# First version of a fused GroupNorm, 1x1 and depthwise convolution, channel attention and residual kernel in raw Bass with hand-placed semaphores

A Trainium2 kernel in raw Bass, reviewed for correctness before it was run.

## The reference

~~~python
import numpy as np
import jax
import jax.numpy as jnp
def _softmax(x, axis=-1):
    return jax.nn.softmax(x, axis=axis)
def _gelu(x):
    return jax.nn.gelu(x, approximate=True)
def _silu(x):
    return jax.nn.silu(x)
def _sigmoid(x):
    return jax.nn.sigmoid(x)
def _layernorm(x, axis=-1, eps=1e-5):
    m = jnp.mean(x, axis=axis, keepdims=True)
    v = jnp.var(x, axis=axis, keepdims=True)
    return (x - m) / jnp.sqrt(v + eps)
def _scatter_add(tgt, idx, src, axis=0):
    return tgt.at[idx].add(src)
def _segment_sum(src, seg, n):
    return jax.ops.segment_sum(src, seg, n)
kernel_name = 'mk_conv_preact_d1_conv_nchw192_9b1ea6'
def setup_inputs(seed: int = 0):
    np.random.seed(seed)
    _w = jnp.asarray
    def _rec_inputs():
        import jax
        import jax.numpy as jnp
        _gk = jax.random.key(seed)
        x = -0.0002221 + 1 * jax.random.normal(jax.random.fold_in(_gk, 1), (2, 192, 256, 256), jnp.float32)
        return x
    x = _rec_inputs()
    def _L0_conv_setup():
        import jax, jax.numpy as jnp
        import numpy as np
        DIM = 192
        HEADS = 8
        EPS = 1e-12
        def _l2norm(t):
            n = jnp.sqrt(jnp.sum(t * t, axis=-1, keepdims=True))
            return t / jnp.maximum(n, EPS)
        key = jax.random.key(seed)
        k1, k2, k3, k4 = jax.random.split(key, 4)
        b, c, h, w = (2, DIM, 256, 256)
        x = jax.random.normal(k1, (b, c, h, w), dtype=jnp.float32)
        qkv_w = jax.random.normal(k2, (3 * c, c), dtype=jnp.float32) * (1.0 / np.sqrt(c))
        dw_w = jax.random.normal(k3, (3 * c, 1, 3, 3), dtype=jnp.float32) * (1.0 / 3.0)
        proj_w = jax.random.normal(k4, (c, c), dtype=jnp.float32) * (1.0 / np.sqrt(c))
        temperature = jnp.ones((HEADS, 1, 1), dtype=jnp.float32)
        return {'x': x, 'qkv_w': qkv_w, 'dw_w': dw_w, 'proj_w': proj_w, 'temperature': temperature}
    _L0_conv_all = _L0_conv_setup()
    _L0_conv_in = {k: v for k, v in _L0_conv_all.items() if k in ('qkv_w', 'dw_w', 'proj_w', 'temperature', )}
    del _L0_conv_all
    return {
        "x": x,
        "L0_conv_qkv_w": _L0_conv_in["qkv_w"],
        "L0_conv_dw_w": _L0_conv_in["dw_w"],
        "L0_conv_proj_w": _L0_conv_in["proj_w"],
        "L0_conv_temperature": _L0_conv_in["temperature"],
    }
def reference(x, L0_conv_qkv_w, L0_conv_dw_w, L0_conv_proj_w, L0_conv_temperature):
    import jax
    import jax.numpy as jnp
    def _L0_conv_ref(x, qkv_w, dw_w, proj_w, temperature):
        import jax, jax.numpy as jnp
        import numpy as np
        DIM = 192
        HEADS = 8
        EPS = 1e-12
        def _l2norm(t):
            n = jnp.sqrt(jnp.sum(t * t, axis=-1, keepdims=True))
            return t / jnp.maximum(n, EPS)
        b, c, h, w = x.shape
        qkv = jnp.einsum('oc,bchw->bohw', qkv_w, x)
        qkv = jax.lax.conv_general_dilated(qkv, dw_w, window_strides=(1, 1), padding='SAME', feature_group_count=3 * c, dimension_numbers=('NCHW', 'OIHW', 'NCHW'))
        q, k, v = jnp.split(qkv, 3, axis=1)
        q = q.reshape(b, HEADS, c, -1)
        k = k.reshape(b, HEADS, c, -1)
        v = v.reshape(b, HEADS, c, -1)
        q = _l2norm(q)
        k = _l2norm(k)
        attn = jnp.einsum('bhcn,bhdn->bhcd', q, k) * temperature
        attn = jax.nn.softmax(attn, axis=-1)
        out = jnp.einsum('bhcd,bhdn->bhcn', attn, v)
        out = out.reshape(b, c, h, w)
        out = jnp.einsum('oc,bchw->bohw', proj_w, out)
        return out
    def _gn(v, G=32, eps=1e-5):
        B_, C_, H_, W_ = v.shape
        g = v.reshape(B_, G, C_ // G, H_, W_)
        m = jnp.mean(g, axis=(2, 3, 4), keepdims=True)
        s = jnp.var(g, axis=(2, 3, 4), keepdims=True)
        return ((g - m) / jnp.sqrt(s + eps)).reshape(v.shape)
    def _ln_c(v, eps=1e-6):
        m = jnp.mean(v, axis=1, keepdims=True)
        s = jnp.var(v, axis=1, keepdims=True)
        return (v - m) / jnp.sqrt(s + eps)
    def _ln_t(v, eps=1e-5):
        m = jnp.mean(v, axis=-1, keepdims=True)
        s = jnp.var(v, axis=-1, keepdims=True)
        return (v - m) / jnp.sqrt(s + eps)
    def _to_tokens(v):
        B_, C_, H_, W_ = v.shape
        return v.reshape(B_, C_, H_ * W_).transpose(0, 2, 1)
    def _from_tokens(t, like):
        B_, C_, H_, W_ = like.shape
        return t.transpose(0, 2, 1).reshape(B_, C_, H_, W_)
    x = x + _L0_conv_ref(_gn(x), L0_conv_qkv_w, L0_conv_dw_w, L0_conv_proj_w, L0_conv_temperature)
    return x
_drawn_inputs = setup_inputs
def setup_inputs(seed=0):
    import zlib
    import numpy as np
    out = dict(_drawn_inputs(seed))
    spreads = {'L0_conv_temperature': (1.0, 0.2)}
    factors = {}
    for name, (base, spread) in spreads.items():
        noise = np.random.default_rng([zlib.crc32(name.encode()), seed]).standard_normal(out[name].shape)
        drawn = base * np.exp(spread * noise) if base else spread * noise
        out[name] = jnp.asarray(drawn.astype(out[name].dtype))
    for name, factor in factors.items():
        out[name] = (out[name] * factor).astype(out[name].dtype)
    return out
~~~

## The kernel

A first version; none has passed the check yet.

The kernel normalises x per group, then streams each batch twice through a two-slot row ring. Pass one builds q and k one row per chunk, accumulates the 192x192 score matrices and the squared norms of all eight heads, and turns them into transposed softmax weights. Pass two rebuilds v, applies attention and projection, and adds the residual. All five engines run concurrently under explicit semaphores, with hardware loops over the middle steps and separate DMA semaphores for ring slots.

~~~python
from contextlib import ExitStack
import concourse.bass as bass
from concourse import mybir
ALU = mybir.AluOpType
ACT = mybir.ActivationFunctionType
F32 = mybir.dt.float32
BF16 = mybir.dt.bfloat16
AX_X = mybir.AxisListType.X
P = 128
BATCH, C, H, W = 2, 192, 256, 256
HEADS, HC = 8, 24
CHUNKS = 8
RPC = H // CHUNKS
HALF = CHUNKS // 2
REST = C - P
L = HC * CHUNKS
LP = L // 2
SETS, STEPS = RPC + 2, RPC
PAD = W + 2
GROUPS = 32
GN_EPS, NORM_EPS = 1e-5, 1e-12
GN_CHUNK = 4096
GN_CHUNKS = C * H * W // P // GN_CHUNK
BN = 512
TAPS = [(dy, dx) for dy in range(3) for dx in range(3)]
BANK = 512
DMA = 16
CONSTS = 11
def conv_preact_kernel(nc, x, w_qkv_t, dw, proj_t, temperature, ident_in, group_avg_in, group_sel_in, out):
    inv_norms = nc.dram_tensor("inv_norms", [2 * C, CHUNKS], F32).ap()
    v_rows = nc.dram_tensor("v_rows", [2, C, CHUNKS, W], F32).ap()
    x_sets = x.rearrange("b c (s r) w -> b c s r w", s=CHUNKS)
    out_sets = out.rearrange("b c (s r) w -> b c s r w", s=CHUNKS)
    x_flat = x.rearrange("b c h w -> b (c h w)").rearrange("b (p k n) -> b p k n", p=P, n=GN_CHUNK)
    with ExitStack() as ctx:
        nc.disable_value_cache = True
        ctx.enter_context(nc.allow_non_contiguous_dma("norms of a few KB are permuted"))
        def sb(name, shape, dt=F32):
            return ctx.enter_context(nc.sbuf_tensor(name, shape, dt))
        def sem(name):
            return ctx.enter_context(nc.semaphore(name))
        w_main = sb("w_main", [P, 3 * C])
        w_rest = sb("w_rest", [P, 3 * C])
        taps = sb("taps", [P, 5, 9])
        proj_main = sb("proj_main", [P, C])
        proj_rest_mem = sb("proj_rest", [P, C])
        proj_rest = proj_rest_mem[REST:P, :]
        ident = sb("ident", [P, P])
        group_avg = sb("group_avg", [P, P])
        group_sel = sb("group_sel", [P, 2, P])
        temp = sb("temp", [LP, HEADS])
        zeros = sb("zeros", [P, W])
        gn = sb("gn", [P, 16])
        gn_scale = sb("gn_scale", [P, 2])
        gn_bias = sb("gn_bias", [P, 2])
        sumsq = sb("sumsq", [P, 3, CHUNKS])
        sq_step = sb("sq_step", [P, 2, 3, CHUNKS])
        nrm = sb("nrm", [P, 4, 3, CHUNKS])
        row_scale = sb("row_scale", [LP, HEADS, 2])
        soft = sb("soft", [LP, 4, HEADS, 2])
        attn_t = sb("attn_t", [LP, 2, HEADS, L])
        x_ring = sb("x_ring", [P, 2, 12, W])
        scores_mem = sb("scores_mem", [P, HEADS * 2 * L])
        u_mem = sb("u_mem", [P, 4 * 3 * CHUNKS * PAD])
        conv_mem = sb("conv_mem", [P, 2 * CHUNKS * W])
        qk_mem = sb("qk_mem", [P, CHUNKS * 2 * 2 * C])
        junk = sb("junk", [P, CHUNKS, W], BF16)
        gn_in = [conv_mem[:, :], qk_mem[:, 0:GN_CHUNK]]
        bn = qk_mem[:, GN_CHUNK:GN_CHUNK + GN_CHUNKS * (GN_CHUNK // BN) * 6].rearrange("p (k s) -> p k s", s=6)
        scores = scores_mem[0:LP, :].rearrange("p (h n) -> p h n", h=HEADS)
        u1 = u_mem[:, :].rearrange("p (m q s w) -> p m q s w", m=3, q=4, s=CHUNKS)
        conv1 = conv_mem[:, :].rearrange("p (q s w) -> p q s w", q=2, s=CHUNKS)
        qk_t = qk_mem[:, :].rearrange("p (x c s) -> p x c s", x=2, s=CHUNKS)
        logits = qk_mem[0:LP, 0:HEADS * 2 * L].rearrange("p (h g n) -> p h g n", h=HEADS, g=2)
        k_scale = conv_mem[0:LP, 0:HEADS * L].rearrange("p (h n) -> p h n", h=HEADS)
        t0, t1 = 4 * CHUNKS * PAD, 6 * CHUNKS * PAD
        u2_main = u1[:, 0]
        u2_rest = u_mem[:, t0:t1].rearrange("p (q s w) -> p q s w", q=4, s=HALF)
        o = t1
        resid = u_mem[:, o:o + 2 * 12 * W].rearrange("p (q s w) -> p q s w", q=2, s=12)
        o += 2 * 12 * W
        ao_main = u_mem[:, o:o + CHUNKS * W].rearrange("p (s w) -> p s w", s=CHUNKS)
        o += CHUNKS * W
        ao_rest = u_mem[REST:P, o:o + CHUNKS * W].rearrange("p (s w) -> p s w", s=CHUNKS)
        o += CHUNKS * W
        assert o <= 12 * CHUNKS * PAD
        v_main = conv1
        v_rest = qk_mem[:, 0:2 * HALF * W].rearrange("p (q s w) -> p q s w", q=2, s=HALF)
        o = 2 * HALF * W
        v_in = qk_mem[0:LP, o:o + 2 * HEADS * W].rearrange("p (h w) -> p h w", h=2 * HEADS)
        o_t = scores_mem[:, :].rearrange("p (x c s) -> p x c s", x=2, s=CHUNKS)
        psum = ctx.enter_context(nc.psum_tensor("psum", [P, 8, BANK], F32))
        consts_loaded = sem("consts_loaded")
        zeroed = sem("zeroed")
        gn_loaded = [sem("gn_loaded0"), sem("gn_loaded1")]
        gn_read = sem("gn_read")
        gn_dve = sem("gn_dve")
        gn_pe = sem("gn_pe")
        gn_act = sem("gn_act")
        gn_step, soft_step = sem("gn_step"), sem("soft_step")
        sums_zeroed = sem("sums_zeroed")
        x1_loaded = [sem("x1_loaded0"), sem("x1_loaded1")]
        x1_normed = sem("x1_normed")
        u1_ready, u1_evac = sem("u1_ready"), sem("u1_evac")
        mac1, conv1_done = sem("mac1"), sem("conv1_done")
        qkt_ready, qkt_evac = sem("qkt_ready"), sem("qkt_evac")
        squared, sq_added = sem("squared"), sem("sq_added")
        scores_ready, scores_added = sem("scores_ready"), sem("scores_added")
        soft_act, soft_dve, soft_pe, soft_dma = sem("soft_act"), sem("soft_dve"), sem("soft_pe"), sem("soft_dma")
        attn_t_evac = sem("attn_t_evac")
        x2_loaded = [sem("x2_loaded0"), sem("x2_loaded1")]
        x2_normed = sem("x2_normed")
        u2_ready, u2_evac = sem("u2_ready"), sem("u2_evac")
        mac2, conv2_done = sem("mac2"), sem("conv2_done")
        v_stored = [sem("v_stored0"), sem("v_stored1")]
        v_loaded = sem("v_loaded")
        ot_ready, ot_evac = sem("ot_ready"), sem("ot_evac")
        ao_ready, ao_evac = sem("ao_ready"), sem("ao_evac")
        proj_ready, resid_done = sem("proj_ready"), sem("resid_done")
        resid_loaded = [sem("resid_loaded0"), sem("resid_loaded1")]
        out_stored = [sem("out_stored0"), sem("out_stored1")]
        block = ctx.enter_context(nc.Block())
        def walk(eng, body):
            for c in range(2, 6):
                body(0, c)
            with eng.Fori(1, STEPS // 4 - 1) as i:
                for c in range(2, 6):
                    body(i, c)
            for c in range(2, 6):
                body(STEPS // 4 - 1, c)
        def first(i, c, t):
            return isinstance(i, int) and 4 * i + c < t
        def at(i, c):
            return 4 * i + c if isinstance(i, int) else None
        def move(i, c, by):
            return i, c + by
        @block.sync
        def _(sp):
            sp.dma_start(w_main[:, :], w_qkv_t[0:P, :]).then_inc(consts_loaded, DMA)
            for half in range(2):
                rows = slice(REST * half, REST * (half + 1))
                sp.dma_start(w_rest[rows, :], w_qkv_t[P:C, :]).then_inc(consts_loaded, DMA)
                sp.dma_start(taps[rows, 4, :], dw[2 * C + P:3 * C, :]).then_inc(consts_loaded, DMA)
            sp.dma_start(taps[:, 0:4, :], dw[0:4 * P, :].rearrange("(m p) k -> p m k", p=P)).then_inc(consts_loaded, DMA)
            sp.dma_start(proj_main[:, :], proj_t[0:P, :]).then_inc(consts_loaded, DMA)
            sp.dma_start(proj_rest, proj_t[P:C, :]).then_inc(consts_loaded, DMA)
            sp.dma_start(ident[:, :], ident_in[:, :]).then_inc(consts_loaded, DMA)
            sp.dma_start(group_avg[:, :], group_avg_in[:, :]).then_inc(consts_loaded, DMA)
            sp.dma_start(group_sel[:, :, :], group_sel_in[:, :, :]).then_inc(consts_loaded, DMA)
            sp.dma_start(temp[:, :], temperature[:, :].partition_broadcast(LP)).then_inc(consts_loaded, DMA)
            def load_set(b, i, c, loaded):
                t, q = at(i, c), c % 2
                sp.wait_ge(consts_loaded, CONSTS * DMA)
                lo, hi = (1 if t == 0 else 0), (CHUNKS - 1 if t == SETS - 1 else CHUNKS)
                if t == 0:
                    row = lambda c0, c1, s0, s1: x_sets[b, c0:c1, s0 - 1:s1 - 1, RPC - 1, :]
                elif t == SETS - 1:
                    row = lambda c0, c1, s0, s1: x_sets[b, c0:c1, s0 + 1:s1 + 1, 0, :]
                else:
                    row = lambda c0, c1, s0, s1: x_sets[b, c0:c1, s0:s1, 4 * i + c - 1, :]
                sp.dma_start(x_ring[:, q, lo:hi, :], row(0, P, lo, hi)).then_inc(loaded[q], DMA)
                sp.dma_start(x_ring[0:REST, q, 8 + lo:12, :], row(P, C, lo, HALF)).then_inc(loaded[q], DMA)
                sp.dma_start(x_ring[REST:P, q, 8:hi + 4, :], row(P, C, HALF, hi)).then_inc(loaded[q], DMA)
            with sp.Fori(0, BATCH) as b:
                def gn_load(k, q):
                    sp.wait_ge(consts_loaded, CONSTS * DMA)
                    sp.dma_start(gn_in[q], x_flat[b, :, k, :]).then_inc(gn_loaded[q], DMA)
                gn_load(0, 0)
                gn_load(1, 1)
                with sp.Fori(1, GN_CHUNKS // 2) as i:
                    for q in range(2):
                        sp.wait_ge(gn_read, b * GN_CHUNKS + 2 * i + q - 1)
                        gn_load(2 * i + q, q)
                load_set(b, 0, 0, x1_loaded)
                load_set(b, 0, 1, x1_loaded)
                def step1(i, c):
                    sp.wait_ge(u1_ready, 6 * (SETS * b + 4 * i + c - 1))
                    load_set(b, i, c, x1_loaded)
                walk(sp, step1)
                sp.wait_ge(soft_dve, 5 * b + 1)
                sp.dma_start(inv_norms.rearrange("(m p) s -> p m s", p=P), nrm[:, 3]).then_inc(soft_dma, DMA)
                sp.wait_ge(soft_dma, DMA * (3 * b + 1))
                q_norms = inv_norms[0:C, :].rearrange("c s -> (c s)").rearrange("(h g p) -> p h g", g=2, p=LP)
                sp.dma_start(row_scale[:, :, :], q_norms).then_inc(soft_dma, DMA)
                k_norms = inv_norms[C:2 * C, :].rearrange("(o c) s -> o (c s)", o=1)
                sp.dma_start(conv_mem[0:LP, 0:HEADS * L], k_norms.partition_broadcast(LP)).then_inc(soft_dma, DMA)
                def load_resid(i, c):
                    q = c % 2
                    r = 4 * i + c - 2
                    sp.wait_ge(consts_loaded, CONSTS * DMA)
                    sp.dma_start(resid[:, q, 0:8, :], x_sets[b, 0:P, :, r, :]).then_inc(resid_loaded[q], DMA)
                    sp.dma_start(resid[0:REST, q, 8:12, :], x_sets[b, P:C, 0:HALF, r, :]).then_inc(resid_loaded[q], DMA)
                    sp.dma_start(resid[REST:P, q, 8:12, :], x_sets[b, P:C, HALF:CHUNKS, r, :]).then_inc(resid_loaded[q], DMA)
                def store_v(i, c):
                    q = c % 2
                    sp.wait_ge(conv2_done, 2 * (STEPS * b + 4 * i + c - 1))
                    sp.dma_start(v_rows[q, 0:P], v_main[:, q]).then_inc(v_stored[q], DMA)
                    sp.dma_start(v_rows[q, P:C, 0:HALF], v_rest[0:REST, q]).then_inc(v_stored[q], DMA)
                    sp.dma_start(v_rows[q, P:C, HALF:CHUNKS], v_rest[REST:P, q]).then_inc(v_stored[q], DMA)
                def load_v(i, c):
                    q = c % 2
                    sp.wait_ge(v_stored[q], 3 * DMA * (STEPS // 2 * b + 2 * i + (c - 2) // 2 + 1))
                    if not first(i, c, 3):
                        sp.wait_ge(ot_ready, 8 * (STEPS * b + 4 * i + c - 2))
                    sp.dma_start(v_in, v_rows[q].rearrange("c s w -> (c s) w").rearrange("(h p) w -> p h w", p=LP)).then_inc(v_loaded, DMA)
                def store_out(i, c):
                    q, r = c % 2, 4 * i + c - 2
                    sp.wait_ge(resid_done, 6 * (STEPS * b + r + 1))
                    sp.wait_ge(consts_loaded, CONSTS * DMA)
                    sp.dma_start(out_sets[b, 0:P, :, r, :], resid[:, q, 0:8, :]).then_inc(out_stored[q], DMA)
                    sp.dma_start(out_sets[b, P:C, 0:HALF, r, :], resid[0:REST, q, 8:12, :]).then_inc(out_stored[q], DMA)
                    sp.dma_start(out_sets[b, P:C, HALF:CHUNKS, r, :], resid[REST:P, q, 8:12, :]).then_inc(out_stored[q], DMA)
                load_set(b, 0, 0, x2_loaded)
                load_set(b, 0, 1, x2_loaded)
                load_resid(0, 2)
                load_resid(0, 3)
                def step2(i, c):
                    sp.wait_ge(u2_ready, 6 * (SETS * b + 4 * i + c - 1))
                    load_set(b, i, c, x2_loaded)
                    if not first(i, c, 3):
                        store_v(*move(i, c, -1))
                        load_v(*move(i, c, -1))
                    if not first(i, c, 5):
                        j, d = move(i, c, -3)
                        store_out(j, d)
                        sp.wait_ge(out_stored[d % 2], 3 * DMA * (STEPS // 2 * b + 2 * j + (d - 2) // 2 + 1))
                        load_resid(j, d + 2)
                walk(sp, step2)
                last = STEPS // 4 - 1
                store_v(last, 5)
                load_v(last, 5)
                store_out(last, 3)
                sp.wait_ge(out_stored[1], 3 * DMA * (STEPS // 2 * b + 2 * last + 1))
                load_resid(last, 5)
                store_out(last, 4)
                store_out(last, 5)
                for q in range(2):
                    sp.wait_ge(out_stored[q], 3 * DMA * STEPS // 2 * (b + 1))
        @block.tensor
        def _(pe):
            pe.wait_ge(consts_loaded, CONSTS * DMA)
            def x_tile(q, s, n):
                half, l = s // HALF, s % HALF
                rows = slice(REST * half, REST * (half + 1))
                return x_ring[:, q, s:s + n, :], rows, x_ring[rows, q, 8 + l:8 + l + n, :]
            def first_conv1(b, i, c):
                T = SETS * b + 4 * i + c
                pe.wait_ge(x1_normed, T + 1)
                for m in range(3):
                    for half in range(2):
                        g = 2 * m + half
                        if not (first(i, c, 1) and g < 2):
                            pe.wait_ge(u1_evac, 6 * T + g - 1)
                        for j in range(2):
                            x0, rows, x1 = x_tile(c % 2, HALF * half + 2 * j, 2)
                            bank = psum[:, 2 * half + j, :]
                            pe.matmul(bank, w_main[:, P * m:P * (m + 1)], x0, start=True, stop=False)
                            mm = pe.matmul(bank, w_rest[rows, P * m:P * (m + 1)], x1, start=False, stop=True)
                        mm.then_inc(u1_ready, 1)
            def transpose_qk(b, i, c, m):
                n = 3 * (STEPS * b + 4 * i + c - 2) + m
                pe.wait_ge(conv1_done, n + 1)
                for j in range(4):
                    if not (first(i, c, 3) and m == 0 and j < 2):
                        pe.wait_ge(qkt_evac, 4 * n + j - 1)
                    for a in range(4):
                        mm = pe.transpose(psum[:, 4 + j % 2, P * a:P * (a + 1)],
                                          conv1[:, (c + m) % 2, HALF * (j % 2) + a, P * (j // 2):P * (j // 2 + 1)], ident[:, :])
                    mm.then_inc(qkt_ready, 1)
            def head_rows(xh, c0):
                return qk_t[:, xh, c0:c0 + HC, :].rearrange("p j s -> p (j s)")
            def make_scores(b, i, c):
                n = STEPS * b + 4 * i + c - 2
                pe.wait_ge(qkt_evac, 12 * (n + 1))
                for h in range(HEADS):
                    if not (first(i, c, 3) and h < 2):
                        pe.wait_ge(scores_added, 8 * n + h - 1)
                    for g in range(2):
                        for xh in range(2):
                            mm = pe.matmul(psum[0:LP, 6 + h % 2, L * g:L * (g + 1)],
                                           head_rows(xh, HC * h)[:, LP * g:LP * (g + 1)],
                                           head_rows(xh, C + HC * h), start=xh == 0, stop=xh == 1)
                    mm.then_inc(scores_ready, 1)
            def first_conv2(b, i, c):
                T = SETS * b + 4 * i + c
                pe.wait_ge(x2_normed, T + 1)
                for g in range(6):
                    if not (first(i, c, 1) and g < 2):
                        pe.wait_ge(u2_evac, 6 * T + g - 1)
                    if g < 4:
                        x0, rows, x1 = x_tile(c % 2, 2 * g, 2)
                        bank = psum[:, g % 2, :]
                        pe.matmul(bank, w_main[:, 2 * C:2 * C + P], x0, start=True, stop=False)
                        mm = pe.matmul(bank, w_rest[rows, 2 * C:2 * C + P], x1, start=False, stop=True)
                    else:
                        for half in range(2):
                            x0, rows, x1 = x_tile(c % 2, HALF * half + 2 * (g - 4), 2)
                            bank = psum[REST * half:REST * (half + 1), g % 2, :]
                            pe.matmul(bank, w_main[:, 2 * C + P:3 * C], x0, start=True, stop=False)
                            mm = pe.matmul(bank, w_rest[rows, 2 * C + P:3 * C], x1, start=False, stop=True)
                    mm.then_inc(u2_ready, 1)
            def attend(b, i, c):
                n = STEPS * b + 4 * i + c - 2
                pe.wait_ge(v_loaded, DMA * (n + 1))
                for k in range(8):
                    if not (first(i, c, 3) and k < 2):
                        pe.wait_ge(ot_evac, 8 * n + k - 1)
                    xh, h0 = k // 4, 2 * (k % 4)
                    for h in range(h0, h0 + 2):
                        for g in range(2):
                            mm = pe.matmul(psum[:, 2 + k % 2, L * (h - h0):L * (h - h0 + 1)],
                                           v_in[:, 2 * h + g, P * xh:P * (xh + 1)], attn_t[:, g, h, :], start=g == 0, stop=g == 1)
                    mm.then_inc(ot_ready, 1)
                pe.wait_ge(ot_evac, 8 * (n + 1))
                for k in range(8):
                    if not (first(i, c, 3) and k < 2):
                        pe.wait_ge(ao_evac, 8 * n + k - 1)
                    s, c0, c1 = 2 * (k // 2), REST * (k % 2), P + REST * (k % 2)
                    for a in range(4):
                        mm = pe.transpose(psum[:, 4 + k % 2, P * a:P * (a + 1)],
                                          o_t[:, a % 2, c0:c1, s + a // 2], ident[:, :])
                    mm.then_inc(ao_ready, 1)
            def project(b, i, c):
                n = STEPS * b + 4 * i + c - 2
                pe.wait_ge(ao_evac, 8 * (n + 1))
                for g in range(6):
                    if not (first(i, c, 3) and g < 2):
                        pe.wait_ge(resid_done, 6 * n + g - 1)
                    for half in ([0] if g < 4 else [0, 1]):
                        s = 2 * g if g < 4 else HALF * half + 2 * (g - 4)
                        rows, cols = (slice(0, P), slice(0, P)) if g < 4 else (
                            slice(REST * half, REST * (half + 1)), slice(P, C))
                        bank = psum[rows, 6 + g % 2, :]
                        pe.matmul(bank, proj_main[:, cols], ao_main[:, s:s + 2, :], start=True, stop=False)
                        mm = pe.matmul(bank, proj_rest[:, cols], ao_rest[:, s:s + 2, :], start=False, stop=True)
                    mm.then_inc(proj_ready, 1)
            with pe.Fori(0, BATCH) as b:
                pe.wait_ge(gn_dve, 5 * b + 1)
                pe.matmul(psum[:, 0, 0:2], group_avg[:, :], gn[:, 0:2], start=True, stop=True).then_inc(gn_pe, 1)
                pe.wait_ge(gn_dve, 5 * b + 2)
                pe.matmul(psum[:, 1, 0:2], group_sel[:, 0, :], gn[:, 4:6], start=True, stop=True)
                pe.matmul(psum[:, 1, 2:4], group_sel[:, 1, :], gn[:, 4:6], start=True, stop=True).then_inc(gn_pe, 1)
                for c in range(3):
                    first_conv1(b, 0, c)
                def step1(i, c):
                    if at(i, c) != SETS - 1:
                        first_conv1(b, *move(i, c, 1))
                    for m in range(3):
                        transpose_qk(b, i, c, m)
                    make_scores(b, i, c)
                walk(pe, step1)
                pe.wait_ge(soft_dve, 5 * b + 5)
                for k in range(8):
                    g, h0 = k // 4, 2 * (k % 4)
                    if k >= 2:
                        pe.wait_ge(attn_t_evac, 8 * b + k - 1)
                    for h in range(h0, h0 + 2):
                        for gq in range(2):
                            mm = pe.transpose(psum[0:LP, 4 + k % 2, L * (h - h0) + LP * gq:L * (h - h0) + LP * (gq + 1)],
                                              logits[:, h, gq, LP * g:LP * (g + 1)], ident[0:LP, 0:LP])
                    mm.then_inc(soft_pe, 1)
                pe.wait_ge(attn_t_evac, 8 * (b + 1))
                for c in range(3):
                    first_conv2(b, 0, c)
                def step2(i, c):
                    if at(i, c) != SETS - 1:
                        first_conv2(b, *move(i, c, 1))
                    if not first(i, c, 4):
                        project(b, *move(i, c, -2))
                    if not first(i, c, 3):
                        attend(b, *move(i, c, -1))
                walk(pe, step2)
                last = STEPS // 4 - 1
                project(b, last, 4)
                attend(b, last, 5)
                project(b, last, 5)
        @block.scalar
        def _(act):
            act.wait_ge(zeroed, 1)
            def normalise(b, i, c, loaded, normed):
                t, q = at(i, c), c % 2
                act.wait_ge(loaded[q], 3 * DMA * (SETS // 2 * b + 2 * i + c // 2 + 1))
                lo, hi = (1 if t == 0 else 0), (CHUNKS - 1 if t == SETS - 1 else CHUNKS)
                def norm(p0, p1, s0, s1, k):
                    part = x_ring[p0:p1, q, s0:s1, :]
                    return act.activation(part, part, ACT.Identity, bias=gn_bias[p0:p1, k:k + 1], scale=gn_scale[p0:p1, k:k + 1])
                norm(0, P, lo, hi, 0)
                if lo == 0 and hi == CHUNKS:
                    norm(0, P, 8, 12, 1).then_inc(normed, 1)
                else:
                    out_main, out_rest, rows = (0, 8, slice(0, REST)) if lo else (CHUNKS - 1, 11, slice(REST, P))
                    norm(0, REST, 8 + lo, 12, 1)
                    norm(REST, P, 8, 4 + hi, 1)
                    act.copy(x_ring[:, q, out_main, :], zeros[:, :])
                    act.copy(x_ring[rows, q, out_rest, :], zeros[rows, :]).then_inc(normed, 1)
            def take_u1(b, i, c):
                T = SETS * b + 4 * i + c
                for m in range(3):
                    if not first(i, c, 4):
                        act.wait_ge(conv1_done, 3 * (STEPS * b + 4 * i + c - 4) + m + 1)
                    for half in range(2):
                        act.wait_ge(u1_ready, 6 * T + 2 * m + half + 1)
                        act.activation(u1[:, m, c % 4, HALF * half:HALF * (half + 1), 1:W + 1],
                                       psum[:, 2 * half:2 * half + 2, :].rearrange("p k (s w) -> p (k s) w", s=2),
                                       ACT.Identity).then_inc(u1_evac, 1)
            def take_qk(b, i, c):
                n0 = 3 * (STEPS * b + 4 * i + c - 2)
                for m in range(3):
                    n = n0 + m
                    if m == 0 and not first(i, c, 3):
                        act.wait_ge(scores_ready, 8 * (STEPS * b + 4 * i + c - 2))
                    for j in range(4):
                        act.wait_ge(qkt_ready, 4 * n + j + 1)
                        act.activation(qk_t[:, j // 2, P * m:P * (m + 1), HALF * (j % 2):HALF * (j % 2 + 1)],
                                       psum[:, 4 + j % 2, :].rearrange("p (s c) -> p c s", s=HALF),
                                       ACT.Identity).then_inc(qkt_evac, 1)
                    if m == 0 and not first(i, c, 4):
                        act.wait_ge(sq_added, STEPS * b + 4 * i + c - 3)
                    if not (first(i, c, 3) and m == 0):
                        act.wait_ge(squared, n)
                    for s in range(CHUNKS):
                        ins = act.activation(junk[:, s, :], conv1[:, (c + m) % 2, s, :], ACT.Square,
                                             accum_out=sq_step[:, c % 2, m, s:s + 1])
                    ins.then_inc(squared, 1)
            def take_u2(b, i, c):
                T = SETS * b + 4 * i + c
                for g in range(6):
                    if g in (0, 4) and not first(i, c, 4):
                        act.wait_ge(conv2_done, 2 * (STEPS * b + 4 * i + c - 4) + g // 4 + 1)
                    act.wait_ge(u2_ready, 6 * T + g + 1)
                    u = u2_main[:, c % 4, 2 * g:2 * g + 2] if g < 4 else u2_rest[:, c % 4, 2 * g - 8:2 * g - 6]
                    act.activation(u[:, :, 1:W + 1], psum[:, g % 2, :].rearrange("p (s w) -> p s w", s=2),
                                   ACT.Identity).then_inc(u2_evac, 1)
            def take_attention(b, i, c):
                n = STEPS * b + 4 * i + c - 2
                if not first(i, c, 3):
                    act.wait_ge(ao_ready, 8 * n)
                for k in range(8):
                    xh, h0 = k // 4, 2 * (k % 4)
                    act.wait_ge(ot_ready, 8 * n + k + 1)
                    act.activation(o_t[:, xh, HC * h0:HC * (h0 + 2), :].rearrange("p c s -> p (c s)"),
                                   psum[:, 2 + k % 2, 0:2 * L],
                                   ACT.Identity).then_inc(ot_evac, 1)
                if not first(i, c, 3):
                    act.wait_ge(proj_ready, 6 * n)
                for k in range(8):
                    act.wait_ge(ao_ready, 8 * n + k + 1)
                    ao = (ao_rest if k % 2 else ao_main)[:, k // 2 * 2:k // 2 * 2 + 2, :]
                    act.activation(ao, psum[REST * (k % 2):P, 4 + k % 2, :].rearrange("p (s w) -> p s w", s=2),
                                   ACT.Identity).then_inc(ao_evac, 1)
            with act.Fori(0, BATCH) as b:
                act.wait_ge(gn_dve, 5 * b + 3)
                act.activation(gn[:, 8:10], gn[:, 6:8], ACT.Sqrt).then_inc(gn_act, 1)
                act.wait_ge(gn_dve, 5 * b + 5)
                for c in range(3):
                    normalise(b, 0, c, x1_loaded, x1_normed)
                    take_u1(b, 0, c)
                normalise(b, 0, 3, x1_loaded, x1_normed)
                def step1(i, c):
                    if at(i, c) != SETS - 1:
                        take_u1(b, *move(i, c, 1))
                    if at(i, c) is None or at(i, c) + 2 < SETS:
                        normalise(b, *move(i, c, 2), x1_loaded, x1_normed)
                    take_qk(b, i, c)
                walk(act, step1)
                act.wait_ge(sq_added, STEPS * (b + 1))
                act.activation(nrm[:, 0], sumsq[:, :, :], ACT.Sqrt).then_inc(soft_act, 1)
                act.wait_ge(soft_dve, 5 * b + 3)
                for h in range(HEADS):
                    for g in range(2):
                        ins = act.activation(logits[:, h, g, :], logits[:, h, g, :], ACT.Exp, bias=soft[:, 1, h, g:g + 1],
                                             accum_out=soft[:, 2, h, g:g + 1])
                ins.then_inc(soft_act, 1)
                for k in range(8):
                    g, h0 = k // 4, 2 * (k % 4)
                    act.wait_ge(soft_pe, 8 * b + k + 1)
                    act.activation(attn_t[:, g, h0:h0 + 2, :], psum[0:LP, 4 + k % 2, 0:2 * L].rearrange("p (h n) -> p h n", h=2),
                                   ACT.Identity).then_inc(attn_t_evac, 1)
                for c in range(3):
                    normalise(b, 0, c, x2_loaded, x2_normed)
                    take_u2(b, 0, c)
                normalise(b, 0, 3, x2_loaded, x2_normed)
                def step2(i, c):
                    if at(i, c) != SETS - 1:
                        take_u2(b, *move(i, c, 1))
                    if at(i, c) is None or at(i, c) + 2 < SETS:
                        normalise(b, *move(i, c, 2), x2_loaded, x2_normed)
                    if not first(i, c, 3):
                        take_attention(b, *move(i, c, -1))
                walk(act, step2)
                take_attention(b, STEPS // 4 - 1, 5)
        @block.vector
        def _(dve):
            dve.wait_ge(zeroed, 1)
            def conv_tile(u, c, tap, acc, done, mac, base, between):
                for k, (dy, dx) in enumerate(TAPS):
                    src = u[:, (c + 2 + dy) % 4, :, dx:dx + W]
                    if k == 0:
                        ins = dve.tensor_scalar(acc, src, tap[:, 0:1], None, ALU.mult)
                    else:
                        dve.wait_ge(mac, base + k)
                        ins = dve.scalar_tensor_tensor(acc, src, tap[:, k:k + 1], acc, ALU.mult, ALU.add)
                    if k == 8:
                        ins.then_inc(done, 1)
                    else:
                        ins.then_inc(mac, 1)
                    between(k)
            with dve.Fori(0, BATCH) as b:
                def gn_chunk(k, q, count):
                    dve.wait_ge(gn_loaded[q], count)
                    for j in range(GN_CHUNK // BN):
                        ins = dve.bn_stats(bn[:, GN_CHUNK // BN * k + j, :], gn_in[q][:, BN * j:BN * (j + 1)])
                    ins.then_inc(gn_read, 1)
                with dve.Fori(0, GN_CHUNKS // 2) as i:
                    for q in range(2):
                        gn_chunk(2 * i + q, q, DMA * (GN_CHUNKS // 2 * b + i + 1))
                dve.wait_ge(gn_read, GN_CHUNKS * (b + 1))
                rows = u_mem[:, :].rearrange("p (r w) -> p r w", w=PAD)
                dve.memset(rows[:, :, 0:1], 0.0)
                dve.memset(rows[:, :, PAD - 1:PAD], 0.0)
                dve.memset(scores_mem[0:LP, :], 0.0)
                dve.memset(sumsq[:, :, :], 0.0).then_inc(sums_zeroed, 1)
                dve.bn_aggr(gn[:, 0:2], bn[:, :, :].rearrange("p k s -> p (k s)")).then_inc(gn_dve, 1)
                dve.wait_ge(gn_pe, 2 * b + 1)
                dve.tensor_copy(gn[:, 4:5], psum[:, 0, 0:1]).then_inc(gn_step, 1)
                dve.tensor_tensor(gn[:, 2:3], gn[:, 0:1], psum[:, 0, 0:1], ALU.subtract).then_inc(gn_step, 1)
                dve.wait_ge(gn_step, 6 * b + 2)
                dve.scalar_tensor_tensor(gn[:, 5:6], gn[:, 2:3], gn[:, 2:3], gn[:, 1:2], ALU.mult, ALU.add).then_inc(gn_dve, 1)
                dve.wait_ge(gn_pe, 2 * b + 2)
                group = psum[:, 1, 0:4].rearrange("p (k v) -> p v k", v=2)
                dve.tensor_scalar(gn[:, 6:8], group[:, 1], GN_EPS, None, ALU.add).then_inc(gn_dve, 1)
                dve.wait_ge(gn_act, b + 1)
                dve.reciprocal(gn[:, 10:12], gn[:, 8:10]).then_inc(gn_step, 1)
                dve.wait_ge(gn_step, 6 * b + 3)
                dve.tensor_tensor(gn[:, 10:12], gn[:, 10:12], gn[:, 6:8], ALU.mult).then_inc(gn_step, 1)
                dve.wait_ge(gn_step, 6 * b + 4)
                dve.tensor_tensor(gn[:, 10:12], gn[:, 10:12], gn[:, 8:10], ALU.add).then_inc(gn_step, 1)
                dve.wait_ge(gn_step, 6 * b + 5)
                dve.tensor_scalar(gn[:, 12:14], gn[:, 10:12], 0.5, None, ALU.mult).then_inc(gn_step, 1)
                dve.wait_ge(gn_step, 6 * b + 6)
                dve.reciprocal(gn_scale[:, :], gn[:, 12:14]).then_inc(gn_dve, 1)
                dve.wait_ge(gn_dve, 5 * b + 4)
                dve.scalar_tensor_tensor(gn_bias[:, :], gn_scale[:, :], -1.0, group[:, 0], ALU.mult, ALU.mult).then_inc(gn_dve, 1)
                def add_scores(i, c, h):
                    n = 8 * (STEPS * b + 4 * i + c - 2) + h
                    dve.wait_ge(scores_ready, n + 1)
                    dve.tensor_tensor(scores[:, h, :], scores[:, h, :], psum[0:LP, 6 + h % 2, 0:2 * L],
                                      ALU.add).then_inc(scores_added, 1)
                def step1(i, c):
                    T, n = SETS * b + 4 * i + c, STEPS * b + 4 * i + c - 2
                    for m in range(3):
                        dve.wait_ge(u1_evac, 6 * T + 2 * m + 2)
                        if not (first(i, c, 3) and m < 2):
                            dve.wait_ge(qkt_ready, 4 * (3 * n + m - 1))
                            dve.wait_ge(squared, 3 * n + m - 1)
                        def between(k, m=m):
                            if m == 0 and 0 < k and not first(i, c, 3):
                                add_scores(*move(i, c, -1), k - 1)
                        conv_tile(u1[:, m], c, taps[:, m], conv1[:, (c + m) % 2], conv1_done, mac1, 24 * n + 8 * m, between)
                walk(dve, step1)
                for h in range(HEADS):
                    add_scores(STEPS // 4 - 1, 5, h)
                def small(ins, k):
                    ins.then_inc(soft_step, 1)
                    dve.wait_ge(soft_step, 7 * b + k)
                dve.wait_ge(soft_act, 2 * b + 1)
                small(dve.tensor_scalar(nrm[:, 1], nrm[:, 0], NORM_EPS, None, ALU.max), 1)
                small(dve.reciprocal(nrm[:, 2], nrm[:, 1]), 2)
                small(dve.tensor_tensor(nrm[:, 2], nrm[:, 2], sumsq[:, :, :], ALU.mult), 3)
                small(dve.tensor_tensor(nrm[:, 2], nrm[:, 2], nrm[:, 1], ALU.add), 4)
                small(dve.tensor_scalar(nrm[:, 2], nrm[:, 2], 0.5, NORM_EPS, ALU.mult, ALU.max), 5)
                dve.reciprocal(nrm[:, 3], nrm[:, 2]).then_inc(soft_dve, 1)
                dve.wait_ge(soft_dma, DMA * 3 * (b + 1))
                small(dve.tensor_tensor(row_scale[:, :, :], row_scale[:, :, :],
                                        temp[:, :].rearrange("p (h o) -> p h o", o=1).to_broadcast([LP, HEADS, 2]), ALU.mult), 6)
                for h in range(HEADS):
                    for g in range(2):
                        ins = dve.scalar_tensor_tensor(logits[:, h, g, :], scores[:, h, L * g:L * (g + 1)],
                                                       row_scale[:, h, g:g + 1], k_scale[:, h, :], ALU.mult, ALU.mult)
                ins.then_inc(soft_dve, 1)
                dve.wait_ge(soft_dve, 5 * b + 2)
                small(dve.tensor_reduce(soft[:, 0], logits[:, :, :, :], AX_X, ALU.max), 7)
                dve.tensor_scalar(soft[:, 1], soft[:, 0], -1.0, None, ALU.mult).then_inc(soft_dve, 1)
                dve.wait_ge(soft_act, 2 * b + 2)
                dve.reciprocal(soft[:, 3], soft[:, 2]).then_inc(soft_dve, 1)
                dve.wait_ge(soft_dve, 5 * b + 4)
                flat = logits[:, :, :, :].rearrange("p h g n -> p (h g) n")
                dve.tensor_tensor(flat, flat, soft[:, 3].rearrange("p h (g o) -> p (h g) o", o=1).to_broadcast(
                    [LP, HEADS * 2, L]), ALU.mult).then_inc(soft_dve, 1)
                def add_resid(i, c, g):
                    q, n = c % 2, STEPS * b + 4 * i + c - 2
                    if g == 0:
                        dve.wait_ge(resid_loaded[q], 3 * DMA * (STEPS // 2 * b + 2 * i + (c - 2) // 2 + 1))
                    dve.wait_ge(proj_ready, 6 * n + g + 1)
                    part = resid[:, q, 2 * g:2 * g + 2, :]
                    dve.tensor_tensor(part, part, psum[:, 6 + g % 2, :].rearrange("p (s w) -> p s w", s=2),
                                      ALU.add).then_inc(resid_done, 1)
                def step2(i, c):
                    T, n = SETS * b + 4 * i + c, STEPS * b + 4 * i + c - 2
                    q = c % 2
                    if not first(i, c, 4):
                        dve.wait_ge(v_stored[q], 3 * DMA * (STEPS // 2 * b + 2 * i + (c - 2) // 2))
                    for m in range(2):
                        dve.wait_ge(u2_evac, 6 * T + (4, 6)[m])
                        def between(k, m=m):
                            g = 9 * m + k - 8
                            if 0 <= g < 6 and not first(i, c, 4):
                                add_resid(*move(i, c, -2), g)
                        conv_tile((u2_main, u2_rest)[m], c, taps[:, 3 + m], (v_main, v_rest)[m][:, q], conv2_done,
                                  mac2, 16 * n + 8 * m, between)
                walk(dve, step2)
                for c in (4, 5):
                    for g in range(6):
                        add_resid(STEPS // 4 - 1, c, g)
        @block.gpsimd
        def _(pool):
            pool.memset(zeros[:, :], 0.0).then_inc(zeroed, 1)
            with pool.Fori(0, BATCH) as b:
                def step(i, c):
                    n = STEPS * b + 4 * i + c - 2
                    if first(i, c, 3):
                        pool.wait_ge(sums_zeroed, b + 1)
                    else:
                        pool.wait_ge(sq_added, n)
                    pool.wait_ge(squared, 3 * (n + 1))
                    pool.tensor_tensor(sumsq[:, :, :], sumsq[:, :, :], sq_step[:, c % 2], ALU.add).then_inc(sq_added, 1)
                walk(pool, step)
def kernel(x, L0_conv_qkv_w, L0_conv_dw_w, L0_conv_proj_w, L0_conv_temperature):
    import numpy as np
    import concourse.bacc as bacc
    from concourse.bass_utils import run_bass_kernel_spmd
    p = np.arange(P)
    ident = np.eye(P, dtype=np.float32)
    group_avg = np.where(p[:, None] // 4 == p[None, :] // 4, 0.25, 0.0).astype(np.float32)
    channel = np.stack([p, P + p % REST])
    per_group = C // GROUPS
    group_sel = np.where(p[:, None, None] // 4 == channel[None] // per_group, 0.25, 0.0).astype(np.float32)
    arrays = {
        "x_in": np.ascontiguousarray(x),
        "w_qkv_t": np.ascontiguousarray(np.asarray(L0_conv_qkv_w).T),
        "dw_in": np.ascontiguousarray(np.asarray(L0_conv_dw_w).reshape(3 * C, 9)),
        "proj_t": np.ascontiguousarray(np.asarray(L0_conv_proj_w).T),
        "temperature": np.ascontiguousarray(np.asarray(L0_conv_temperature).reshape(1, HEADS)),
        "ident_in": ident,
        "group_avg_in": group_avg,
        "group_sel_in": group_sel,
    }
    nc = bacc.Bacc("TRN2", target_bir_lowering=False, num_devices=1)
    args = [nc.dram_tensor(name, a.shape, mybir.dt.from_np(a.dtype), kind="ExternalInput").ap()
            for name, a in arrays.items()]
    out = nc.dram_tensor("out_dram", (BATCH, C, H, W), F32, kind="ExternalOutput").ap()
    conv_preact_kernel(nc, *args, out)
    r = run_bass_kernel_spmd(nc, [arrays], core_ids=[0])
    return r.results[0]["out_dram"]
~~~

## The check

The check is the build for the chip, then a run in the instruction-level simulator with its race detector on. The run must end, and the outputs must be finite and agree with the reference within bounds. The ways it can end:

A. it passes
B. a data race: two accesses to the same memory (SBUF, PSUM or DRAM) that nothing orders, a PSUM bank conflict among them
C. a semaphore race: a wait that different increments can meet, or an increment or clear that is not ordered with a wait and can change what the wait sees
D. deadlock or hang: instructions wait on each other for ever, whether the build finds the cycle, the simulator stops, or the run times out
E. NaN or inf turns up in an output or on the way
F. wrong values: finite, but they differ from the reference by more than the check allows
G. a read of memory that was never written or still holds another tile's data, or an access out of bounds
H. the build refuses the kernel: no space, an operand or instruction that the hardware rules do not allow, or a check of the builder such as low-precision accumulation
I. the chip stops the program with an error

## The review, before the run

**Constants.** SP issues these DMAs on `consts_loaded`:
- `w_main`: 1
- `w_rest` and `taps[rows, 4, :]`, twice: 4
- `taps[:, 0:4, :]`: 1
- `proj_main`, `proj_rest`, `ident`, `group_avg`, `group_sel`, `temp`: 6

That is 12 increments of 16, total 192. The code has `CONSTS = 11`, so every wait asks for 176.

All twelve are in flight together when PE reaches `pe.wait_ge(consts_loaded, CONSTS * DMA)` and SP reaches the same wait in `gn_load`. The Trainium skill's page "DMA: Bandwidth & Descriptors" says DMAs are not FIFO per issuing engine and only the full count proves that the data landed. Any eleven completions, or partial counts from all twelve, can therefore meet 176. The twelfth increment is unordered with the wait.

If the detector treats one queue as ordered, `temp` is the transfer left uncovered. DVE reads it in the `row_scale` multiply and never waits on `consts_loaded` itself. Repeating the wait for 176 in `load_set`, `load_resid` and `store_out` does not prove the twelfth landed.

**Second pass, waits between engines.** Take b=0.
- ACT at t=3 runs `take_u2(4)`, `normalise(5)`, then `take_attention` for step 0. `normalise(5)` needs `x2_loaded[1]` at 144, so set 5 must be loaded.
- SP loads set 5 at t=5, after its t=4 body. There `load_v(0, 3)` waits `ot_ready` >= 8.
- PE's `attend(0, 2)` issues groups k=0 and 1, then at k=2 waits `ot_evac` >= 1. That increment comes from the `take_attention` queued behind `normalise(5)`.

`ot_ready` stops at 2, so ACT, SP and PE wait on each other. This is a real cycle, but it lies after both GroupNorm and the whole first pass. The constants wait runs first.

**Checked and found safe.**
- GroupNorm loads: 24 chunks, `gn_read` >= 24b+2i+q-1 frees the right slot. `gn_loaded` is one semaphore per slot.
- `gn_dve` has 5 increments per batch, `gn_step` 6, `soft_step` 7, `soft_dve` 5, `soft_act` 2. All match their waits.
- First-pass ring: set t is loaded after `u1_ready` >= 6(34b+t-1), which covers set t-2.
- `u1` has four slots. Set t waits for `conv1_done` of step t-4, the last reader of set t-4.
- `conv1` alternates by `(c + m) % 2`. DVE waits on both `qkt_ready` and `squared` for tile n-2.
- `mac1` advances 8 per tile with base 24n+8m. `mac2` uses 16n+8m. Both match.
- PSUM banks: u1 0-3, transposes 4-5, scores 6-7. Second pass uses pairs 0-1, 2-3, 4-5, 6-7. Each reuse waits for the evacuation two groups back.
- Accumulation groups sharing a bank are closed one after another or lie in different quadrants, so `start=True` destroys no open sum.
- Overlays: second-pass regions end at 22624 of `u_mem`'s 24768 columns. Pads are zeroed again each batch. `resid` and `k_scale` loads follow `soft_dve`.
- `v_rows` reuse is covered by `ot_ready`. `inv_norms` reuse is covered by `soft_dve`.
- SBUF is about 204,000 bytes per partition, under the usable limit of about 208 KiB.
- Layouts: (channel, chunk) as the 192 head rows, the g/p split at 96, halo rows, tap order and projection halves agree with the reference.
- Numerics: fp32 throughout apart from the discarded bf16 squares. Square roots get a Newton step.

**Smaller doubts.** The shapes accepted by `partition_broadcast` on a [1, N] view, matmul's [P,2,256] against [P,512], and the positional arguments of `tensor_reduce` depend on the builder.

The place deserving least trust is the `consts_loaded` count. It is reached at the very start, with transfers outstanding. The second-pass cycle would stop the run if that were let through.

Chances: A 1%, B 10%, C 55%, D 27%, E 1%, F 1%, G 1%, H 4%, I 0%.

Forecast: C

## The result

The version failed with a semaphore race.

~~~text
SemaphoreRace: SP (I-30041) waits for semaphore $100 consts_loaded >= 176, which can be met by SP (I-52) (incremented it to 16), SP (I-53) (incremented it to 32), SP (I-54) (incremented it to 48), SP (I-55) (incremented it to 64), SP (I-56) (incremented it to 80), SP (I-57) (incremented it to 96), SP (I-58) (incremented it to 112), SP (I-59) (incremented it to 128), SP (I-60) (incremented it to 144), SP (I-61) (incremented it to 160), SP (I-62) (incremented it to 176) and also by SP (I-53) (incremented it to 32), SP (I-54) (incremented it to 48), SP (I-55) (incremented it to 64), SP (I-56) (incremented it to 80), SP (I-57) (incremented it to 96), SP (I-58) (incremented it to 112), SP (I-59) (incremented it to 128), SP (I-60) (incremented it to 144), SP (I-61) (incremented it to 160), SP (I-62) (incremented it to 176), SP (I-63) (incremented it to 192): on hardware the wait may pass after either.
~~~

## The repair

A later version passed the same check. Against the failing version:

~~~diff
--- before.py
+++ after.py
@@ -25,7 +25,7 @@
 TAPS = [(dy, dx) for dy in range(3) for dx in range(3)]
 BANK = 512
 DMA = 16
-CONSTS = 11
+CONSTS = 12
 def conv_preact_kernel(nc, x, w_qkv_t, dw, proj_t, temperature, ident_in, group_avg_in, group_sel_in, out):
     inv_norms = nc.dram_tensor("inv_norms", [2 * C, CHUNKS], F32).ap()
     v_rows = nc.dram_tensor("v_rows", [2, C, CHUNKS, W], F32).ap()
@@ -210,13 +210,18 @@
                     sp.dma_start(out_sets[b, 0:P, :, r, :], resid[:, q, 0:8, :]).then_inc(out_stored[q], DMA)
                     sp.dma_start(out_sets[b, P:C, 0:HALF, r, :], resid[0:REST, q, 8:12, :]).then_inc(out_stored[q], DMA)
                     sp.dma_start(out_sets[b, P:C, HALF:CHUNKS, r, :], resid[REST:P, q, 8:12, :]).then_inc(out_stored[q], DMA)
+                def load_next(i, c):
+                    sp.wait_ge(u2_ready, 6 * (SETS * b + 4 * i + c + 1))
+                    load_set(b, *move(i, c, 2), x2_loaded)
                 load_set(b, 0, 0, x2_loaded)
                 load_set(b, 0, 1, x2_loaded)
                 load_resid(0, 2)
                 load_resid(0, 3)
+                for c in (0, 1):
+                    load_next(0, c)
                 def step2(i, c):
-                    sp.wait_ge(u2_ready, 6 * (SETS * b + 4 * i + c - 1))
-                    load_set(b, i, c, x2_loaded)
+                    if at(i, c) is None or at(i, c) + 2 < SETS:
+                        load_next(i, c)
                     if not first(i, c, 3):
                         store_v(*move(i, c, -1))
                         load_v(*move(i, c, -1))
@@ -234,8 +239,8 @@
                 load_resid(last, 5)
                 store_out(last, 4)
                 store_out(last, 5)
-                for q in range(2):
-                    sp.wait_ge(out_stored[q], 3 * DMA * STEPS // 2 * (b + 1))
+            for q in range(2):
+                sp.wait_ge(out_stored[q], 3 * DMA * STEPS // 2 * BATCH)
         @block.tensor
         def _(pe):
             pe.wait_ge(consts_loaded, CONSTS * DMA)
@@ -612,6 +617,8 @@
                 for c in (4, 5):
                     for g in range(6):
                         add_resid(STEPS // 4 - 1, c, g)
+                for q in range(2):
+                    dve.wait_ge(out_stored[q], 3 * DMA * STEPS // 2 * (b + 1))
         @block.gpsimd
         def _(pool):
             pool.memset(zeros[:, :], 0.0).then_inc(zeroed, 1)
~~~

## Which parts matter

Each of these was run through the same check:

- the repair without its part at lines 237 to 238 (from `for q in range(2):`) of the failing version: passed the check
- the repair without its part at lines 615 to 615 (from `@block.gpsimd`) of the failing version: passed the check
- only the part of the repair at lines 28 to 28 (from `CONSTS = 11`) of the failing version: deadlocked ("DeadlockException: Deadlock detected! / simulate(): machine quiescent with 24 timeline(s) still parked — deadlock: /   core 0 I-17449: parked on SemWait { wait: SyncWait { sync_type: semaphore, id: 130, ant_name: Some("x2_loaded1"), wait_mode: sem_ge_reg, wait_value: None, wait_reg: Some("Activation_tmp_17446") }, receive_overhead_ns: 8 }")
- the repair without its part at lines 217 to 219 (from `def step2(i, c):`) of the failing version: deadlocked ("DeadlockException: Deadlock detected! / simulate(): machine quiescent with 24 timeline(s) still parked — deadlock: /   core 0 I-17441: parked on SemWait { wait: SyncWait { sync_type: semaphore, id: 130, ant_name: Some("x2_loaded1"), wait_mode: sem_ge_reg, wait_value: None, wait_reg: Some("Activation_tmp_17438") }, receive_overhead_ns: 8 }")
- only the part of the repair at lines 213 to 213 (from `load_set(b, 0, 0, x2_loaded)`) of the failing version: failed with a semaphore race, as before
- only the part of the repair at lines 237 to 238 (from `for q in range(2):`) of the failing version: failed with a semaphore race, as before

## Why

**The fault.** `CONSTS = 11`, but the SP block issues twelve transfers that carry `.then_inc(consts_loaded, DMA)`. They are `w_main`, then `w_rest` and `taps[rows, 4, :]` twice over, `taps[:, 0:4, :]`, `proj_main`, `proj_rest`, `ident`, `group_avg`, `group_sel` and `temp`. That is 1 + 4 + 7 = 12 increments of 16, a total of 192. Every wait asks for `CONSTS * DMA` = 176.

**The message.** It lists I-52 to I-63 with running totals from 16 to 192, which are these twelve transfers. In code order I-52 is the `w_main` load and I-63 the `temp` load. It gives two sets of eleven that reach 11 × 16 = 176: I-52 to I-62, which leaves out `temp`, and I-53 to I-63, which leaves out `w_main`. Nothing orders the twelve completions, so a wait for 176 does not say which transfer is still missing. The waiter is on SP. The block has this wait in `gn_load`, `load_set`, `load_resid` and `store_out`, and the message does not say which of them is I-30041.

**What removes it.** `CONSTS = 12` makes the waits ask for 192. Only all twelve increments together reach that value, so this cures the race and does not merely silence the check. With that line alone the race report is gone and the run deadlocks.

**The second fault, behind the first.** That deadlock has ACT parked on `x2_loaded1`. The positions below are for b=0, with t = 4i+c.

- SP at t=4 runs `load_set` for set 4, then `store_v(0, 3)`, then `load_v(0, 3)`, which waits for `ot_ready` >= 8. It loads set 5 only at t=5.
- PE at t=3 runs `first_conv2` for set 4, then `attend` for t=2. Groups k=0 and k=1 raise `ot_ready` to 2. Group k=2 waits for `ot_evac` >= 1.
- ACT at t=3 runs `take_u2` for set 4, then `normalise` for set 5, then `take_attention` for t=2, which gives `ot_evac`. The `normalise` needs `x2_loaded[1]` >= 144, and sets 1 and 3 give 96.

ACT waits for SP, SP for PE, and PE for ACT. The tool names only ACT's semaphore. The other two legs come from the code and agree with it.

The repair loads two steps ahead. `load_next` at t=3 waits for `u2_ready` >= 24, meaning PE has finished sets 0 to 3. It then loads set 5 into the slot that set 3 has left. This comes before `load_v(0, 3)`, so ACT gets past `normalise`. The two `load_next` calls before `walk` supply sets 2 and 3, and the guard `at(i, c) + 2 < SETS` stops after set 33. Without the part at lines 217 to 219 the same semaphore deadlocks again, so that part is needed. The part at line 213 only defines `load_next`. Alone it leaves the race in place, but the part at 217 to 219 calls it.

**What has nothing to do with it.** Moving SP's `out_stored` wait out of the batch loop is not needed: the repair without that part passed. The DVE wait on `out_stored` is not needed either: the repair without it passed. What remains is `CONSTS = 12` with `load_next` and its calls. Each `out_stored` change was left out singly; leaving out both together was not run.

**Not settled.** With SP's wait moved out and no DVE wait, the code shows no explicit wait between the last stores from `resid` and the next batch's memsets of the pad columns in `u_mem`. That variant passed, and the output does not say what ordered the two. Whether the short wait ever changed a value was not run.

## On a chip

The short wait can pass on a chip with a transfer outstanding, since 176 is 16 short of the total, and that transfer need not be `temp`, since the Trainium skill's page "DMA: Bandwidth & Descriptors" says that completions are not FIFO per issuing engine. In this kernel harm looks unlikely, by inference: PE first reads the constants after `gn_dve`, which follows `gn_loaded`, and that page has each DMA engine's increment land only after that engine's earlier writes, while the 128-partition GroupNorm loads use all 16 engines. No chip run is shown.

## The review in hindsight

The review was right. The deciding step was to list the constant transfers one by one, reach "12 increments of 16, total 192", and set that against `CONSTS = 11`. It also said that any eleven completions can meet 176, and the tool names two such sets.

Its second-pass cycle was confirmed as well. With only the count corrected, the run deadlocked with ACT parked on `x2_loaded1`, the semaphore on which the review worked out a wait for 144 for set 5; the printed message does not show the value. It put the race first because the constants wait comes at the start of the program, and that settled C over D.

Its builder doubts about `partition_broadcast`, matmul shapes and `tensor_reduce` are closed by the passing version, which leaves those lines unchanged.

One gap: it named where `temp` is read but did not follow the constants to their first use. PE's first read of them comes only after the GroupNorm loads, so, by the inference above, the unordered wait is probably less dangerous for the data than the review's text suggests.

## What to carry to other kernels

Where one semaphore counts a batch of loads, count the increments through every loop and compare the total with the constant in the wait; where the loads are in flight together, a wait below the full total can be met by different sets of transfers. Then keep reading past the first fault: here the corrected count alone ran into a deadlock. When a ring load is issued by a queue that also waits on later pipeline stages, check that the load an engine needs before it can feed those stages comes ahead of that wait in code order.
